# Moving the transposed negative row maxima from their staging tile into the query stacks in the attention phase, and the semaphores that guard the staging tile

A Trainium2 kernel in raw Bass, reviewed for correctness before it was run.

## The reference

~~~python
import numpy as np
import jax
import jax.numpy as jnp
def _softmax(x, axis=-1):
    return jax.nn.softmax(x, axis=axis)
def _gelu(x):
    return jax.nn.gelu(x, approximate=True)
def _silu(x):
    return jax.nn.silu(x)
def _sigmoid(x):
    return jax.nn.sigmoid(x)
def _layernorm(x, axis=-1, eps=1e-05):
    m = jnp.mean(x, axis=axis, keepdims=True)
    v = jnp.var(x, axis=axis, keepdims=True)
    return (x - m) / jnp.sqrt(v + eps)
def _scatter_add(tgt, idx, src, axis=0):
    return tgt.at[idx].add(src)
def _segment_sum(src, seg, n):
    return jax.ops.segment_sum(src, seg, n)
kernel_name = 'mk_macaron_d1_jaxref_r8_6a0c5b'
def setup_inputs(seed: int=0):
    np.random.seed(seed)
    _w = jnp.asarray
    def _L0_attn_setup():
        import jax, jax.numpy as jnp
        import numpy as np
        D_MODEL = 128
        NUM_HEADS = 16
        HEAD_DIM = D_MODEL // NUM_HEADS
        key = jax.random.key(seed)
        ks = jax.random.split(key, 9)
        B, S = (2, 256)
        s = 1.0 / np.sqrt(D_MODEL)
        return {'x': jax.random.normal(ks[0], (B, S, D_MODEL), dtype=jnp.float32), 'Wq': jax.random.normal(ks[1], (D_MODEL, D_MODEL), dtype=jnp.float32) * s, 'bq': jnp.zeros((D_MODEL,), dtype=jnp.float32), 'Wk': jax.random.normal(ks[2], (D_MODEL, D_MODEL), dtype=jnp.float32) * s, 'bk': jnp.zeros((D_MODEL,), dtype=jnp.float32), 'Wv': jax.random.normal(ks[3], (D_MODEL, D_MODEL), dtype=jnp.float32) * s, 'bv': jnp.zeros((D_MODEL,), dtype=jnp.float32), 'Wo': jax.random.normal(ks[4], (D_MODEL, D_MODEL), dtype=jnp.float32) * s, 'bo': jnp.zeros((D_MODEL,), dtype=jnp.float32)}
    _L0_attn_in = _L0_attn_setup()
    def _L0_ffn_setup():
        import jax, jax.numpy as jnp
        import numpy as np
        D_MODEL, D_FF, N_EXPERTS, TOP_K = (128, 512, 8, 2)
        BATCH, SEQ = (2, 256)
        key = jax.random.key(seed)
        ks = jax.random.split(key, 10)
        s = 0.02
        return {'x': jax.random.normal(ks[0], (BATCH, SEQ, D_MODEL), jnp.float32), 'Wg': jax.random.normal(ks[1], (D_MODEL, N_EXPERTS), jnp.float32) * s, 'W1': jax.random.normal(ks[2], (N_EXPERTS, D_MODEL, D_FF), jnp.float32) * s, 'b1': jnp.zeros((N_EXPERTS, D_FF), jnp.float32), 'W2': jax.random.normal(ks[3], (N_EXPERTS, D_FF, D_MODEL), jnp.float32) * s, 'b2': jnp.zeros((N_EXPERTS, D_MODEL), jnp.float32), 'Ws1': jax.random.normal(ks[4], (D_MODEL, D_FF), jnp.float32) * s, 'bs1': jnp.zeros((D_FF,), jnp.float32), 'Ws2': jax.random.normal(ks[5], (D_FF, D_MODEL), jnp.float32) * s, 'bs2': jnp.zeros((D_MODEL,), jnp.float32)}
    _L0_ffn_in = _L0_ffn_setup()
    _d = {'L0_attn_x': _L0_attn_in['x'], 'L0_attn_Wq': _L0_attn_in['Wq'], 'L0_attn_bq': _L0_attn_in['bq'], 'L0_attn_Wk': _L0_attn_in['Wk'], 'L0_attn_bk': _L0_attn_in['bk'], 'L0_attn_Wv': _L0_attn_in['Wv'], 'L0_attn_bv': _L0_attn_in['bv'], 'L0_attn_Wo': _L0_attn_in['Wo'], 'L0_attn_bo': _L0_attn_in['bo'], 'L0_ffn_Wg': _L0_ffn_in['Wg'], 'L0_ffn_W1': _L0_ffn_in['W1'], 'L0_ffn_b1': _L0_ffn_in['b1'], 'L0_ffn_W2': _L0_ffn_in['W2'], 'L0_ffn_b2': _L0_ffn_in['b2'], 'L0_ffn_Ws1': _L0_ffn_in['Ws1'], 'L0_ffn_bs1': _L0_ffn_in['bs1'], 'L0_ffn_Ws2': _L0_ffn_in['Ws2'], 'L0_ffn_bs2': _L0_ffn_in['bs2']}
    _x0 = _d['L0_attn_x']
    _d['L0_attn_x'] = jax.random.normal(jax.random.fold_in(jax.random.key(seed), 1), (8, 512, 128), dtype=_x0.dtype)
    del _x0
    return _d
def reference(L0_attn_x, L0_attn_Wq, L0_attn_bq, L0_attn_Wk, L0_attn_bk, L0_attn_Wv, L0_attn_bv, L0_attn_Wo, L0_attn_bo, L0_ffn_Wg, L0_ffn_W1, L0_ffn_b1, L0_ffn_W2, L0_ffn_b2, L0_ffn_Ws1, L0_ffn_bs1, L0_ffn_Ws2, L0_ffn_bs2):
    def _L0_attn_ref(x, Wq, bq, Wk, bk, Wv, bv, Wo, bo):
        import jax, jax.numpy as jnp
        import numpy as np
        D_MODEL = 128
        NUM_HEADS = 16
        HEAD_DIM = D_MODEL // NUM_HEADS
        B, S, _ = x.shape
        def heads(y):
            return y.reshape(B, S, NUM_HEADS, HEAD_DIM).transpose(0, 2, 1, 3)
        Q = heads(x @ Wq + bq)
        K = heads(x @ Wk + bk)
        V = heads(x @ Wv + bv)
        scale = 1.0 / np.sqrt(HEAD_DIM).astype(np.float32)
        scores = jnp.einsum('bhqd,bhkd->bhqk', Q, K) * scale
        attn = jax.nn.softmax(scores, axis=-1)
        ctx = jnp.einsum('bhqk,bhkd->bhqd', attn, V)
        ctx = ctx.transpose(0, 2, 1, 3).reshape(B, S, D_MODEL)
        return ctx @ Wo + bo
    def _L0_ffn_ref(x, Wg, W1, b1, W2, b2, Ws1, bs1, Ws2, bs2):
        import jax, jax.numpy as jnp
        import numpy as np
        D_MODEL, D_FF, N_EXPERTS, TOP_K = (128, 512, 8, 2)
        BATCH, SEQ = (2, 256)
        B, S, D = x.shape
        xf = x.reshape(B * S, D)
        T = B * S
        logits = xf @ Wg
        top_vals, top_idx = jax.lax.top_k(logits, TOP_K)
        top_w = jax.nn.softmax(top_vals, axis=-1)
        combine = jnp.zeros((T, N_EXPERTS), x.dtype).at[jnp.arange(T)[:, None], top_idx].add(top_w)
        h = jax.nn.relu(jnp.einsum('td,edf->tef', xf, W1) + b1)
        sparse = jnp.einsum('te,tef,efd->td', combine, h, W2)
        sparse = sparse + combine @ b2
        shared = jax.nn.relu(xf @ Ws1 + bs1) @ Ws2 + bs2
        out = sparse + shared
        return out.reshape(B, S, D)
    x = L0_attn_x
    x = x + 0.5 * _L0_ffn_ref(_layernorm(x, axis=-1), L0_ffn_Wg, L0_ffn_W1, L0_ffn_b1, L0_ffn_W2, L0_ffn_b2, L0_ffn_Ws1, L0_ffn_bs1, L0_ffn_Ws2, L0_ffn_bs2)
    x = x + _L0_attn_ref(_layernorm(x, axis=-1), L0_attn_Wq, L0_attn_bq, L0_attn_Wk, L0_attn_bk, L0_attn_Wv, L0_attn_bv, L0_attn_Wo, L0_attn_bo)
    x = x + 0.5 * _L0_ffn_ref(_layernorm(x, axis=-1), L0_ffn_Wg, L0_ffn_W1, L0_ffn_b1, L0_ffn_W2, L0_ffn_b2, L0_ffn_Ws1, L0_ffn_bs1, L0_ffn_Ws2, L0_ffn_bs2)
    return x
_drawn_inputs = setup_inputs
def setup_inputs(seed=0):
    import zlib
    import numpy as np
    out = dict(_drawn_inputs(seed))
    spreads = {'L0_attn_bq': (0.0, 0.724),
     'L0_attn_bk': (0.0, 0.8),
     'L0_attn_bv': (0.0, 0.1),
     'L0_attn_bo': (0.0, 0.1),
     'L0_ffn_b1': (0.0, 0.38),
     'L0_ffn_b2': (0.0, 0.1),
     'L0_ffn_bs1': (0.0, 0.281),
     'L0_ffn_bs2': (0.0, 0.1)}
    factors = {}
    for name, (base, spread) in spreads.items():
        noise = np.random.default_rng([zlib.crc32(name.encode()), seed]).standard_normal(out[name].shape)
        drawn = base * np.exp(spread * noise) if base else spread * noise
        out[name] = jnp.asarray(drawn.astype(out[name].dtype))
    for name, factor in factors.items():
        out[name] = (out[name] * factor).astype(out[name].dtype)
    return out
~~~

## The kernel before

This version passed the check below.

Parts that the change does not touch are left out, as marked.

~~~python
from contextlib import ExitStack
import concourse.bass as bass
from concourse import mybir
F32 = mybir.dt.float32
F32R = mybir.dt.float32r
BF16 = mybir.dt.bfloat16
U32 = mybir.dt.uint32
I32 = mybir.dt.int32
ALU = mybir.AluOpType
ACT = mybir.ActivationFunctionType
AX = mybir.AxisListType
P = 128
def wait(eng, sem, value):
    if not isinstance(value, int) or value > 0:
        eng.wait_ge(sem, value)
def exists(k, count):
    return not isinstance(k, int) or 0 <= k < count
def steps(eng, first, last, loop_from, loop_to, body):
    for k in range(first, loop_from):
        body(k, k % 2, k // 2)
    if loop_to > loop_from:
        with eng.Fori(loop_from // 2, loop_to // 2) as i:
            for par in range(2):
                body(i * 2 + par, par, i)
    for k in range(loop_to, last):
        body(k, k % 2, k // 2)
def macaron(nc, x_in, Wq, bq, Wk, bk, Wv, bv, Wo, bo, Wg, W1, b1, W2, b2, Ws1, bs1, Ws2, bs2, out):
    BATCH, SEQ, D = x_in.shape
    E, _, F = W1.shape
    H = 16
    HD = D // H
    SCALE = 1.0 / float(HD) ** 0.5
    TOP = 2
    T = BATCH * SEQ
    NT = T // P
    QT = SEQ // P
    BLK = 512
    SUB = BLK // P
    FC = F // P
    NSH = T // BLK
    NEX = TOP * T // BLK + E
    REGION = T + BLK
    PAD = E * REGION
    PAD_BLOCKS = NEX - TOP * T // BLK
    ROWS = PAD + PAD_BLOCKS * BLK
    LOGBLK = BLK.bit_length() - 1
    G = 4
    R = H // G
    RP = P // R
    assert D == P and SEQ == BLK and E == 8 and G * R == H
    x_rows = x_in.rearrange("b s d -> (b s) d")
    out_rows = out.rearrange("b s d -> (b s) d")
    xs = nc.dram_tensor("sorted_rows", (ROWS, D), F32, kind="Internal").ap()
    ys = nc.dram_tensor("expert_rows", (NEX * BLK, D), F32, kind="Internal").ap()
    HK = 3 * HD
    q_dram, k_dram = [[nc.dram_tensor(f"{n}_stacks_{par}", (H, HK, SEQ), F32, kind="Internal").ap()
                       for par in range(2)] for n in ("q", "k")]
    zero_rows = xs[PAD:PAD + BLK, :]
    nmax_dram = [nc.dram_tensor(f"neg_max_{g}", (R * 2, QT * P), F32, kind="Internal").ap() for g in range(G)]
    ctx = ExitStack()
    with ctx:
        def sb(name, shape, dt=F32):
            return ctx.enter_context(nc.sbuf_tensor("sb_" + name, shape, dt))
        def sem(name):
            return ctx.enter_context(nc.semaphore(name))
        def sem2(name):
            return [sem(f"{name}_{i}") for i in range(2)]
        ident = sb("ident", [P, P])
        ones_bf = sb("ones_bf", [P, P], BF16)
        before_bf = sb("before_bf", [P, P], BF16)
        iota_e = sb("iota_e", [P, E])
        iota_b = sb("iota_b", [1, NEX])
        neg_half = sb("neg_half", [P, QT])
        scan_one = sb("scan_one", [P, E]); region_start = sb("region_start", [P, E])
        wq = sb("wq", [P, D]); wk = sb("wk", [P, D]); wv = sb("wv", [P, D]); wo = sb("wo", [P, D])
        bq_col = sb("bq_col", [P, 1]); bk_col = sb("bk_col", [P, 1]); bqs_col = sb("bqs_col", [P, 1])
        bv_col = sb("bv_col", [P, 1]); bo_rows = sb("bo_rows", [P, D])
        wg = sb("wg", [P, E]); wg_hi = sb("wg_hi", [P, E], F32R); wg_lo = sb("wg_lo", [P, E], F32R)
        b1_col = sb("b1_col", [P, E * FC]); b2_col = sb("b2_col", [P, E])
        bs1_col = sb("bs1_col", [P, FC]); bs2_col = sb("bs2_col", [P, 1])
        X = sb("X", [P, NT, D])
        xn = sb("xn", [P, NT, D])
        bn = sb("bn", [P, 2, 2, QT, 6]); mv = sb("mv", [P, 2, 2, QT, 2])
        vare = sb("vare", [P, 2, QT]); rstd = sb("rstd", [P, 2, 2, QT])
        xT = sb("xT", [P, 2 * NSH, BLK], F32R)
        xT_hi, xT_lo = xT[:, 0:NSH, :], xT[:, NSH:2 * NSH, :]
        logits = sb("logits", [P, QT, E]); top_v = sb("top_v", [P, QT, E]); top_i = sb("top_i", [P, QT, E], U32)
        top_f = sb("top_f", [P, NT, 2]); gap = sb("gap", [P, NT]); gate = sb("gate", [P, 2, NT])
        hot = sb("hot", [P, QT, 2, E]); hot_bf = sb("hot_bf", [P, QT, E], BF16)
        next_row = sb("next_row", [P, E])
        row = sb("row", [P, QT, E]); row_f = sb("row_f", [P, NT, 2])
        row_i = sb("row_i", [P, NT, 2], U32); result_i = sb("result_i", [P, NT, 2], U32)
        shift = sb("shift", [P, E])
        size = sb("size", [P, E]); size_i = sb("size_i", [1, E], I32)
        blocks_i = sb("blocks_i", [P, E], I32); blocks = sb("blocks", [P, E]); blocks_upto = sb("blocks_upto", [P, E])
        unused = sb("unused", [1, E]); blk_cmp = sb("blk_cmp", [1, NEX, E]); blk_f = sb("blk_f", [1, NEX])
        blk_e = sb("blk_e", [1, NEX], I32); blk_at = sb("blk_at", [1, NEX], I32)
# ... lines 98 to 112 left out
        of_expert = picked[:, :, :, :, :].rearrange("p a b c d -> p (a b c d)")[:, 0:NT * 2 * E]\
            .rearrange("p (t e) -> p t e", e=E)
        q_st = xb
        k_st = xT[:, :, :].rearrange("p (g r) n -> p g r n", r=R)
        MAX_ROW = R * HK
        v_st = sb("v_st", [P, 2, QT, G * R, RP])
        qk_hi = sb("qk_hi", [P, 2, SEQ], F32R); qk_lo = sb("qk_lo", [P, 2, SEQ], F32R)
        xnT = sb("xnT", [P, SEQ])
        RING = 8
        probs = sb("probs", [P, RING, SEQ])
        ctx_raw = sb("ctx_raw", [P, SEQ]); rden = sb("rden", [P, QT, R])
        ctx_n = sb("ctx_n", [P, QT, D]); ctxT = sb("ctxT", [P, SEQ])
        nmax = sb("nmax", [P, 2, R, QT]); nmax_parts = sb("nmax_parts", [P, 2, R, 2, QT])
        nmaxT = sb("nmaxT", [R * 2 * QT, P], F32R)
        bank = ctx.enter_context(nc.psum_tensor("banks", [P, 8, BLK], F32))
        const_in = sem("const_in"); aside = sem("aside"); x_first = sem("x_first"); x_loaded = sem("x_loaded")
        wg_in = sem("wg_in"); wg_parts = sem("wg_parts")
        pool_const = sem("pool_const"); dve_const = sem("dve_const"); pads_zero = sem("pads_zero")
        out_done = sem("out_done")
        def sems(tag, names):
            return {n: sem(f"{n}_{tag}") for n in names.split()}
        rt, sh, ex = [], [], []
        for f in range(2):
            s = sems(f"route{f}", "stats mv var rstd xn xT_ps xT_hi xT_lo logit_ps logits maths hot count_ps counted "
                                  "rows results gap exp blk filled combined")
            s["picked"] = sem2(f"picked_{f}"); s["scattered"] = sem2(f"scattered_{f}")
            rt.append(s)
            for kind, group in (("shared", sh), ("expert", ex)):
                s = sems(f"{kind}{f}", "h_ps relu h_hi h_lo h_used yT rows_ps rows")
                if kind == "expert":
                    s |= sems(f"{kind}{f}", "w1_hi w1_lo w2_hi w2_lo x_ps x_hi x_lo")
                    s["loaded"] = sem2(f"loaded_{kind}{f}")
                    s["stored"] = sem2(f"stored_{kind}{f}")
                group.append(s)
        at = sems("att", "init biased stats mv var rstd xn nmax_parts s_ps s_read st_ps probs pv_ps ctx_raw rden "
                         "nmaxT_ps nmaxT turn_ps turned ctxT_ps ctxT o_ps added v_ps v xT_ps xT q_ps q k_ps k "
                         "qk_z qk_hi")
        kept = sem("kept")
        nmax_out = sem("nmax_out")
        nmax_in = sem2("nmax_in")
        qk_out = sem("qk_out"); stack_const = sem("stack_const")
        stack_in = sem2("stack_in")
        block = ctx.enter_context(nc.Block())
        def alone(eng):
            eng.sem_inc(aside, 1)
        H_BANK, O_BANK, T_BANK, Y_BANK = 0, 4, 6, 7
        AHEAD = 2
        def pe_turn(pe, s, t, rows, to):
            for j in range(SUB):
                mm = pe.transpose(to[:, j * P:(j + 1) * P], rows[:, j, :], ident[:, :])
            mm.then_inc(s["xT_ps"], 1)
        def pe_turn_all(pe, s, before):
            pe.wait_ge(before["rows"], NEX)
            for t in range(NSH):
                pe.wait_ge(s["xT_lo"], NSH + t - 1)
                pe_turn(pe, s, t, xn[:, SUB * t:SUB * (t + 1), :], bank[:, t % 2, :])
            pe.wait_ge(s["xT_lo"], 2 * NSH)
        def pe_logits(pe, s, o, xT_hi, xT_lo):
            for j in range(SUB):
                oj, xh, xl = o[:, j * E:(j + 1) * E], xT_hi[:, j * P:(j + 1) * P], xT_lo[:, j * P:(j + 1) * P]
                pe.matmul(oj, xh, wg_hi[:, :], start=True, stop=False)
                pe.matmul(oj, xh, wg_lo[:, :], start=False, stop=False)
                mm = pe.matmul(oj, xl, wg_hi[:, :], start=False, stop=True)
            mm.then_inc(s["logit_ps"], 1)
        def pe_count(pe, s, o):
            for j in range(QT):
                for i in range(j):
                    pe.matmul(o[:, j * E:(j + 1) * E], ones_bf[:, :], hot_bf[:, i, :], start=i == 0, stop=False)
                pe.matmul(o[:, j * E:(j + 1) * E], before_bf[:, :], hot_bf[:, j, :], start=j == 0, stop=True)
            for j in range(QT):
                mm = pe.matmul(o[:, QT * E:(QT + 1) * E], ones_bf[:, :], hot_bf[:, j, :], start=j == 0, stop=j == QT - 1)
            mm.then_inc(s["count_ps"], 1)
        def pe_route(pe):
            s = rt[0]
            o = bank[:, T_BANK, :]
            def beside(k, place):
                b = k + AHEAD
                if b >= NSH:
                    return
                if place == 0:
                    pe.wait_ge(s["xn"], SUB * (b + 1))
                    wait(pe, s["counted"], b)
                    pe_turn(pe, s, b, xn[:, SUB * b:SUB * (b + 1), :], o)
                elif place == 1:
# ... lines 197 to 206 left out
        def pe_blocks(pe, s, count, routed, beside=None):
# ... lines 208 to 211 left out
            def turn_x(k, par, half):
                pe.wait_ge(s["loaded"][par], 48 * (half + 1))
                wait(pe, s["x_lo"], k)
                for j in range(SUB):
                    mm = pe.transpose(bank[:, T_BANK, j * P:(j + 1) * P], x_rows_sb[:, par, j, :], ident[:, :])
                mm.then_inc(s["x_ps"], 1)
            def hidden(k, par, c):
# ... lines 219 to 223 left out
                else:
# ... lines 225 to 228 left out
                    xl = xT_lo[:, at_k, :].rearrange("p o n -> p (o n)")
                wait(pe, s["h_lo"], FC * (k - 1) + c + 1)
                product(bank[:, H_BANK + c, :], wh, wl, xh, xl, True, True).then_inc(s["h_ps"], 1)
            def output(k, par, c):
# ... lines 233 to 238 left out
                if c == 0:
                    wait(pe, s["yT"], k - 1)
                pe.wait_ge(s["h_lo"], FC * k + c + 1)
                product(bank[:, O_BANK + par, :], wh, wl, h_hi[:, c, :], h_lo[:, c, :],
                        c == 0, c == FC - 1).then_inc(s["h_used"], 1)
            def turn_y(k, par):
                pe.wait_ge(s["yT"], k + 1)
                wait(pe, s["rows"], k)
                for j in range(SUB):
                    mm = pe.transpose(bank[:, Y_BANK, j * P:(j + 1) * P], yT[:, par, j * P:(j + 1) * P], ident[:, :])
# ... lines 249 to 277 left out
        def act_blocks(act, s, f, count, routed, beside=None):
# ... lines 279 to 281 left out
            def x_hi(k, par):
                act.wait_ge(s["x_ps"], k + 1)
                wait(act, s["h_ps"], FC * (k - 1))
                act.activation(xb_hi[:, par, :], bank[:, T_BANK, :], ACT.Copy).then_inc(s["x_hi"], 1)
            def relu(k, c, e):
# ... lines 287 to 290 left out
            def hi(k, c):
                act.wait_ge(s["relu"], FC * k + c + 1)
                wait(act, s["h_used"], FC * (k - 1) + c + 1)
                act.activation(h_hi[:, c, :], bank[:, H_BANK + c, :], ACT.Copy).then_inc(s["h_hi"], 1)
            def y(k, par):
                e = expert(k) if routed else None
                bias = bs2_col[:, 0:1] if e is None else b2_col[:, bass.ds(e, 1)]
                act.wait_ge(s["h_used"], FC * (k + 1))
                wait(act, s["rows_ps"], k - 1)
                act.activation(yT[:, par, :], bank[:, O_BANK + par, :], ACT.Identity, bias=bias)\
                   .then_inc(s["yT"], 1)
# ... lines 302 to 317 left out
        def tile(k, j=0):
            return slice(k + j, k + j + 1) if isinstance(k, int) else bass.ds(k + j, 1)
        def kind(s):
            return 1 if s is at else 0
        def entry(b):
            return slice(b * QT, (b + 1) * QT) if isinstance(b, int) else bass.ds(b * QT, QT)
        def dve_stats(dve, s, t, par, j):
            if j == 0:
                alone(dve)
            dve.bn_stats(bn[:, kind(s), par, j, :], X[:, tile(t * QT, j), :].rearrange("p o d -> p (o d)"))\
               .then_inc(s["stats"], 1)
        def dve_aggregate(dve, s, t, par):
            dve.wait_ge(s["stats"], QT * (t + 1))
            wait(dve, s["xn"], QT * (t - 1))
            alone(dve)
            for j in range(QT):
                dve.bn_aggr(mv[:, kind(s), par, j, :], bn[:, kind(s), par, j, :]).then_inc(s["mv"], 1)
        def pool_rstd(pool, s, t, par):
            k = kind(s)
            pool.wait_ge(s["mv"], QT * (t + 1))
            wait(pool, s["rstd"], t)
            pool.tensor_scalar(vare[:, k, :], mv[:, k, par, :, 1], 1e-5, None, ALU.add).then_inc(s["var"], 1)
            pool.wait_ge(s["var"], t + 1)
            pool.tensor_tensor(rstd[:, k, par, :], vare[:, k, :], neg_half[:, :], ALU.pow).then_inc(s["rstd"], 1)
        def dve_norm(dve, s, t, par, to, j):
            k = kind(s)
            if j == 0:
                dve.wait_ge(s["rstd"], t + 1)
            dve.tensor_scalar(to[:, j, :], X[:, tile(t * QT, j), :].rearrange("p o d -> p (o d)"),
                              mv[:, k, par, j, 0:1], rstd[:, k, par, j:j + 1], ALU.subtract, ALU.mult)\
               .then_inc(s["xn"], 1)
        def wide(ap, n, axis):
            shape = list(ap.shape)
            return ap.unsqueeze(axis).to_broadcast(shape[:axis] + [n] + shape[axis:])
        TOP_STEPS, MATHS = 6, 2 * QT + 6
        MATHS_ALL, BLOCK_STEPS = MATHS * NSH, 12
        def dve_top(dve, s, b, o, i):
# ... lines 355 to 358 left out
            elif i == 1:
                dve.wait_ge(s["logits"], b + 1)
                alone(dve)
                for j in range(QT):
                    dve.max(top_v[:, j, :], logits[:, j, :]).then_inc(s["maths"], 1)
            elif i == 2:
                dve.wait_ge(s["maths"], done + QT)
                alone(dve)
                for j in range(QT):
                    dve.max_index(top_i[:, j, :], top_v[:, j, :], logits[:, j, :]).then_inc(s["maths"], 1)
# ... lines 369 to 380 left out
        PLACE_STEPS = 4
# ... lines 382 to 503 left out
        def dve_blocks(dve, s, count, routed, beside=None):
            def w1(k, par, half):
                dve.wait_ge(s["loaded"][par], 48 * (half + 1))
                wait(dve, s["h_ps"], FC * (k - 1))
                dve.tensor_copy(w1_hi[:, par, :, :], w1_raw[:, par, :].rearrange("d (p c) -> d c p", c=FC))\
                   .then_inc(s["w1_hi"], 1)
            def w2(k, par, half):
                dve.wait_ge(s["loaded"][par], 48 * (half + 1))
                wait(dve, s["h_used"], FC * (k - 1))
                dve.tensor_copy(w2_hi[:, par, :, :].rearrange("p c d -> p (c d)"), w2_raw[:, par, :])\
                   .then_inc(s["w2_hi"], 1)
# ... lines 515 to 522 left out
            def rows(k, par, half):
                dve.wait_ge(s["rows_ps"], k + 1)
                if routed:
                    wait(dve, s["stored"][par], 16 * half)
                    dve.tensor_copy(y_rows[:, par, :, :].rearrange("p s d -> p (s d)"), bank[:, Y_BANK, :])\
                       .then_inc(s["rows"], 1)
# ... lines 529 to 533 left out
            def combine(k, b, par, half):
                wait(dve, s["rows"], k - 1)
                for i in range(2 * QT):
                    dve_combine(dve, rt[1], b, par, half, i)
# ... lines 538 to 573 left out
        def pool_scatter(pool, f, b, rows):
# ... lines 575 to 578 left out
            for t in range(QT):
                for j in range(2):
                    pool.indirect_dma_start(xs, bass.IndirectOffsetOnAxis(ap=row_i[:, QT * b + t, j:j + 1], axis=0),
                                            rows[:, t, :], None).then_inc(s["scattered"][b % 2], 16)
        def pool_route(pool):
# ... lines 584 to 615 left out
        def pool_gather(pool, f, t):
            s = rt[f]
            if t == 0:
                pool.wait_ge(s["results"], 1)
                for par in range(2):
                    pool.wait_ge(ex[f]["stored"][par], 16 * NEX // 2)
            wait(pool, s["combined"], 2 * QT * (t - 1))
            for j in range(QT):
                for e in range(2):
                    pool.indirect_dma_start(picked[:, t % 2, j, e, :], None, ys,
                                            bass.IndirectOffsetOnAxis(ap=result_i[:, QT * t + j, e:e + 1], axis=0))\
                        .then_inc(s["picked"][t % 2], 16)
        def sp_blocks(sp, s, f, count):
            def load(k, par, half):
                at_k = slice(k, k + 1) if isinstance(k, int) else bass.ds(k, 1)
                e = sp.value_load(blk_e[0:1, at_k], min_val=0, max_val=E - 1)
                rows_k = bass.ds(sp.value_load(blk_at[0:1, at_k], min_val=0, max_val=ROWS // BLK - 1) * BLK, BLK)
                wait(sp, s["w1_lo"], k - 1)
                wait(sp, s["w2_lo"], k - 1)
                wait(sp, s["x_ps"], k - 1)
                alone(sp)
                sp.dma_start(w1_raw[:, par, :], W1[bass.ds(e, 1), :, :].rearrange("o d f -> (o d) f"))\
                  .then_inc(s["loaded"][par], 16)
# ... lines 639 to 642 left out
            def store(k, par):
                rows_k = slice(k * BLK, (k + 1) * BLK) if isinstance(k, int) else bass.ds(k * BLK, BLK)
                sp.wait_ge(s["rows"], k + 1)
                alone(sp)
                sp.dma_start(ys[rows_k, :].rearrange("(s p) d -> p s d", p=P), y_rows[:, par, :, :])\
                  .then_inc(s["stored"][par], 16)
# ... lines 649 to 662 left out
        FIRST_ROUND, ROUNDS = -2, BATCH + 2
        ST_BANK, S_BANK, CTX_BANK, MISC_BANK = 0, 2, 6, 7
        STEPS = G * QT * R
        MISC = {2: ("logit", -2, 0), 6: ("nmaxT", 0, 1), 10: ("turn", -1, G - 1), 14: ("ctxT", -1, 0),
                18: ("o", -1, 0), 22: ("nmaxT", 0, 2), 26: ("turn", 0, 0), 28: ("v", 1, 0), 31: ("xT", 2, 0),
                35: ("q", 2, 0), 39: ("nmaxT", 0, 3), 43: ("turn", 0, 1), 46: ("k", 2, 0), 50: ("count", -2, 0),
                54: ("nmaxT", 1, 0), 58: ("turn", 0, 2), 62: ("rT", -1, 0)}
        for name, (made, read) in dict(rT=("xT_ps", "xT_lo"), logit=("logit_ps", "logits"),
                                       count=("count_ps", "counted")).items():
            at[name + "_ps"], at[name] = rt[1][made], rt[1][read]
        READ = {"rT": "rT", "logit": "logit", "count": "count", "nmaxT": "nmaxT", "turn": "turned", "ctxT": "ctxT", "o": "added", "v": "v", "xT": "xT", "q": "q", "k": "k"}
        def number(what, b, g):
            return G * b + g + 1 if what in ("nmaxT", "turn") else b + 1
        def present(t, what, db, g):
            return exists(t + db, BATCH)
# ... lines 678 to 689 left out
        def entry_ahead(t, j):
            ahead = j + 2 * QT * R
            return t + ahead // STEPS, ahead % STEPS
        def heads(ap, r, rows):
            return ap[RP * r:RP * r + rows]
        def pe_attention(pe):
            def scores(b, j):
# ... lines 697 to 699 left out
                if j % 2 == 0:
                    wait(pe, at["s_read"], STEPS // 2 * b + j // 2 - 1)
                mm = pe.matmul(bank[:, S_BANK + j % 4, :], q_st[:, g, qt * P:(qt + 1) * P], k_st[:, g, r, :],
                               start=True, stop=True)
                if j % 2:
                    mm.then_inc(at["s_ps"], 1)
            def scores_t(b, s):
                g, kt, r = s // (QT * R), s // R % QT, s % R
                if s % (QT * R) == 0:
                    pe.wait_ge(nmax_in[g % 2], 16 * (G // 2 * b + g // 2 + 1))
                wait(pe, at["probs"], STEPS * b + s - 1)
                pe.matmul(bank[:, ST_BANK + s % 2, :], k_st[:, g, r, kt * P:(kt + 1) * P],
                          q_st[:, g, :], start=True, stop=True).then_inc(at["st_ps"], 1)
            def context(b, par, q):
                g, kt = q // QT, q % QT
# ... lines 715 to 717 left out
                if kt == 0:
                    wait(pe, at["ctx_raw"], G * b + g)
                for r in range(R):
                    mm = pe.matmul(heads(bank, r, RP)[:, CTX_BANK, :], v_st[:, par, kt, g * R + r, :],
                                   probs[:, (R * q + r) % RING, :], start=kt == 0, stop=kt == QT - 1)
                mm.then_inc(at["pv_ps"], 1)
            def misc(t, par, step):
# ... lines 725 to 736 left out
                if what == "count":
                    pe.wait_ge(rt[1]["hot"], b + 1)
                    return pe_count(pe, rt[1], o)
                if what == "nmaxT":
                    pe.wait_ge(at["nmax_parts"], 2 * (G * b + g + 1))
                    mm = pe.transpose(o[0:2 * R * QT, 0:P],
# ... lines 743 to 786 left out
        LOOP = (2, BATCH - 2)
        QK_PARTS = 2 * 3
        STACK_CONSTS = R
        def act_attention(act):
            def prob(b, s):
                act.wait_ge(at["st_ps"], STEPS * b + s + 1)
                wait(act, at["pv_ps"], G * QT * b + s // R - 1)
                act.activation(probs[:, s % RING, :], bank[:, ST_BANK + s % 2, :], ACT.Exp).then_inc(at["probs"], 1)
            def context_out(b, g):
                act.wait_ge(at["pv_ps"], QT * (G * b + g + 1))
                wait(act, at["turn_ps"], G * b + g)
                act.activation(ctx_raw[:, :], bank[:, CTX_BANK, :], ACT.Copy).then_inc(at["ctx_raw"], 1)
            def misc(t, par, half, step):
# ... lines 800 to 817 left out
            def qk_parts(t, step):
# ... lines 819 to 821 left out
                if what in ("q", "k"):
                    i = 0 if what == "q" else 1
                    act.wait_ge(at["qk_z"], 2 * b + i + 1)
                    wait(act, qk_out, 16 * QK_PARTS * b)
                    act.activation(qk_hi[:, i, :], m, ACT.Copy).then_inc(at["qk_hi"], 1)
            def round_(t, par, half):
# ... lines 828 to 832 left out
                    if exists(t, BATCH):
                        prob(t, s)
                    if s in MISC and MISC[s][0] in ("ctxT", "v", "xT", "q", "k", "rT") and present(t, *MISC[s]):
                        misc(t, par, half, s)
                    if s - 1 in MISC and present(t, *MISC[s - 1]):
                        qk_parts(t, s - 1)
            steps(act, FIRST_ROUND, ROUNDS, LOOP[0], LOOP[1], round_)
        TOP_AT, PLACE_AT = (5, 8, 12, 14, 17), (53, 55, 57)
        def dve_attention(dve):
            def maxima(b, j):
                g, qt, r = j // (QT * R), j // R % QT, j % R
                dve.wait_ge(at["s_ps"], STEPS // 2 * b + j // 2 + 1)
                slot2 = S_BANK + j % 4 - 1
                dve.tensor_reduce(nmax[:, g % 2, r - 1:r + 1, qt], bank[:, slot2:slot2 + 2, :],
                                  AX.X, ALU.max, negate=True).then_inc(at["s_read"], 1)
            def max_parts(b, g):
                n = G * b + g
                hi, lo = nmax_parts[:, g % 2, :, 0, :], nmax_parts[:, g % 2, :, 1, :]
                dve.wait_ge(at["s_read"], 2 * QT * (n + 1))
                wait(dve, at["nmaxT_ps"], n - 1)
                dve.tensor_copy(hi.bitcast(F32R), nmax[:, g % 2, :, :]).then_inc(at["nmax_parts"], 1)
                dve.wait_ge(at["nmax_parts"], 2 * n + 1)
                dve.tensor_tensor(lo.bitcast(F32R), nmax[:, g % 2, :, :], hi, ALU.subtract)\
                   .then_inc(at["nmax_parts"], 1)
            def misc(t, par, half, step):
                what, db, g = MISC[step]
                b = t + db
                m = bank[:, MISC_BANK, :]
                if what == "rT":
                    dve.wait_ge(rt[1]["xT_hi"], b + 1)
                    dve.tensor_tensor(xrT_lo, m, xrT_hi.bitcast(F32), ALU.subtract).then_inc(rt[1]["xT_lo"], 1)
                elif what == "logit":
                    dve_top(dve, rt[1], b, m, 0)
                elif what == "count":
                    dve_place(dve, rt[1], b, m, 0)
                elif what == "nmaxT":
                    n = G * b + g
                    dve.wait_ge(at["nmaxT_ps"], n + 1)
                    wait(dve, nmax_out, 16 * n)
                    dve.tensor_copy(nmaxT[:, :], m[0:2 * R * QT, 0:P]).then_inc(at["nmaxT"], 1)
                elif what == "turn":
                    n = G * b + g
                    mv4 = m.rearrange("p (q r c) -> p q r c", r=R, c=RP)
                    dve.wait_ge(at["turn_ps"], n + 1)
                    if g == 0:
                        wait(dve, at["ctxT_ps"], b)
                    dve.reciprocal(rden[:, :, :], mv4[:, :, :, HD]).then_inc(at["rden"], 1)
                    dve.wait_ge(at["rden"], n + 1)
                    dve.tensor_tensor(ctx_n[:, :, g * R * HD:(g + 1) * R * HD].rearrange("p q (r d) -> p q r d", d=HD),
                                      mv4[:, :, :, 0:HD],
                                      rden[:, :, :].unsqueeze(3).to_broadcast([P, QT, R, HD]),
                                      ALU.mult).then_inc(at["turned"], 1)
                elif what == "o":
                    dve.wait_ge(at["biased"], b + 1)
                    dve.wait_ge(at["o_ps"], b + 1)
                    at_b = slice(b * QT, (b + 1) * QT) if isinstance(b, int) else bass.ds(b * QT, QT)
                    dve.tensor_tensor(X[:, at_b, :], m.rearrange("p (q d) -> p q d", d=D), X[:, at_b, :],
                                      ALU.add).then_inc(at["added"], 1)
                elif what in ("q", "k"):
                    i = 0 if what == "q" else 1
                    dve.wait_ge(at["qk_hi"], 2 * b + i + 1)
                    dve.tensor_tensor(qk_lo[:, i, :], m, qk_hi[:, i, :].bitcast(F32), ALU.subtract)\
                       .then_inc(at[what], 1)
            def round_(t, par, half):
                for s in range(STEPS):
                    if exists(t + 2, BATCH):
                        if s % 2 and s < 4 * QT:
                            dve_combine(dve, rt[0], t + 2, par, half + 1, s // 2)
                        if 4 * QT < s <= 5 * QT:
                            dve_stats(dve, at, t + 2, par, s - 4 * QT - 1)
                        if s == 5 * QT + 1:
                            dve_aggregate(dve, at, t + 2, par)
                        if 26 <= s < 26 + QT:
                            dve_norm(dve, at, t + 2, par, xa[:, par, :, :], s - 26)
                    if exists(t - 1, BATCH):
                        if s % 2 and 33 <= s < 33 + 2 * QT:
                            if s == 33:
# ... lines 910 to 923 left out
                    if s % 4 in (0, 3):
                        j = s - 1 if s % 4 == 0 else s - 2
                        ahead, of = entry_ahead(t, j)
                        if exists(ahead, BATCH):
                            maxima(ahead, of)
                            if of % (QT * R) == QT * R - 1:
                                max_parts(ahead, of // (QT * R))
                    if s in MISC and MISC[s][0] in ("nmaxT", "turn", "o", "q", "k", "rT", "logit", "count") and present(t, *MISC[s]):
                        misc(t, par, half, s)
            steps(dve, FIRST_ROUND, ROUNDS, LOOP[0], LOOP[1], round_)
        def pool_attention(pool):
            pool_gather(pool, 0, 0)
            for t in range(FIRST_ROUND, ROUNDS):
                if t > FIRST_ROUND and t + 3 < BATCH:
                    pool_gather(pool, 0, t + 3)
                if t + 2 < BATCH:
                    pool_rstd(pool, at, t + 2, t % 2)
                    x = X[:, QT * (t + 2):QT * (t + 3), :]
                    pool.wait_ge(at["xn"], QT * (t + 3))
                    pool.tensor_tensor(x, x, bo_rows[:, :].unsqueeze(1).to_broadcast([P, QT, D]), ALU.add)\
                        .then_inc(at["biased"], 1)
                if t == FIRST_ROUND:
                    pool_gather(pool, 0, t + 3)
                if 0 <= t - 1 < BATCH:
                    pool_rstd(pool, rt[1], t - 1, (t - 1) % 2)
                if 0 <= t - 2:
                    pool_scatter(pool, 1, t - 2, xr[:, t % 2, :, :])
                    pool.tensor_copy(xn[:, QT * (t - 2):QT * (t - 1), :], xr[:, t % 2, :, :]).then_inc(kept, 1)
        def sp_attention(sp):
            def stack(b, par, g):
                if g == 0:
                    sp.wait_ge(qk_out, 16 * QK_PARTS * (b + 1))
                    alone(sp)
                if not isinstance(b, int) or b > 0:
                    sp.wait_ge(at["st_ps"], STEPS * (b - 1) + QT * R * (g + 1))
                    alone(sp)
                elif g >= 2:
                    sp.wait_ge(at["s_ps"], QT * R // 2 * (g - 2) + 1)
                sp.dma_start(q_st[0:MAX_ROW, g, :].bitcast(F32),
                             q_dram[par][R * g:R * (g + 1)].rearrange("r x n -> (r x) n")).then_inc(stack_in[g % 2], 16)
                sp.dma_start(q_st[MAX_ROW:P, g, :].bitcast(F32),
                             zero_rows[0:(P - MAX_ROW) * SEQ // D, :].rearrange("(p a) d -> p (a d)", p=P - MAX_ROW))\
                  .then_inc(stack_in[g % 2], 16)
                for r in range(R):
                    sp.dma_start(k_st[HK * r:HK * (r + 1), g, r, :].bitcast(F32), k_dram[par][R * g + r])\
                      .then_inc(stack_in[g % 2], 16)
            def maxima(b, g):
                n = G * b + g
                sp.wait_ge(at["nmaxT"], n + 1)
                alone(sp)
                sp.dma_start(nmax_dram[g].rearrange("a (q p) -> (a q) p", p=P), nmaxT[:, :].bitcast(F32))\
                  .then_inc(nmax_out, 16)
                sp.wait_ge(nmax_out, 16 * (n + 1))
                alone(sp)
                sp.dma_start(q_st[MAX_ROW:MAX_ROW + 2 * R, g, :].bitcast(F32), nmax_dram[g]).then_inc(nmax_in[g % 2], 16)
            def parts(b, par):
                for i, (what, to, order) in enumerate((("q", q_dram[par], (qk_hi, qk_hi, qk_lo)),
                                                       ("k", k_dram[par], (qk_lo, qk_hi, qk_hi)))):
                    sp.wait_ge(at[what], b + 1)
                    alone(sp)
                    for x in range(3):
                        sp.dma_start(to[:, HD * x:HD * (x + 1), :], order[x][:, i, :].bitcast(F32)).then_inc(qk_out, 16)
            def round_(t, par, half):
                for g in range(G):
                    b, of = (t, g + 3) if g == 0 else (t + 1, g - 1)
                    if exists(b, BATCH):
                        stack(b, par if g == 0 else 1 - par, of)
                    b, of = (t, g + 1) if g + 1 < G else (t + 1, 0)
                    if exists(b, BATCH):
                        maxima(b, of)
                if exists(t + 2, BATCH):
                    parts(t + 2, par)
            sp.wait_ge(at["init"], G + 2)
            for r in range(R):
                row = MAX_ROW + 2 * r
                sp.dma_start(k_st[row:row + 2, :, r, :].bitcast(F32), probs[0:2 * G, 4, :])\
                  .then_inc(stack_const, 16)
            steps(sp, FIRST_ROUND, ROUNDS, LOOP[0], LOOP[1], round_)
        @block.sync
        def _(sp):
            first = QT * P
            sp.dma_start(X[:, 0:QT, :], x_rows[0:first, :].rearrange("(t p) d -> p t d", p=P)).then_inc(x_first, 16)
            sp.dma_start(wg[:, :], Wg).then_inc(wg_in, 16)
            sp.dma_start(X[:, QT:NT, :], x_rows[first:T, :].rearrange("(t p) d -> p t d", p=P)).then_inc(x_loaded, 16)
            column = lambda v: v.rearrange("(p o) -> p o", o=1)
            loads = [(ws1_raw, Ws1), (ws2_raw, Ws2.rearrange("(p c) d -> p (c d)", c=FC)),
                     (bs1_col[:, :], bs1.rearrange("(p c) -> p c", c=FC)), (bs2_col[:, :], column(bs2)),
                     (b1_col[:, :].rearrange("p (e c) -> p e c", c=FC), b1.rearrange("e (p c) -> p e c", c=FC)),
                     (b2_col[:, :], b2.rearrange("e d -> d e")),
                     (wq[:, :], Wq), (wk[:, :], Wk), (wv[:, :], Wv), (wo[:, :], Wo),
                     (bq_col[:, :], column(bq)), (bk_col[:, :], column(bk)), (bv_col[:, :], column(bv)),
                     (bo_rows[:, :], bo.unsqueeze(0).to_broadcast([P, D]))]
            assert len(loads) == LOADS
# ... lines 1017 to 1103 left out
LOADS = 14
POOL_CONSTS = 7
DVE_CONSTS = 10
_INS = ["L0_attn_x", "L0_attn_Wq", "L0_attn_bq", "L0_attn_Wk", "L0_attn_bk", "L0_attn_Wv", "L0_attn_bv",
        "L0_attn_Wo", "L0_attn_bo", "L0_ffn_Wg", "L0_ffn_W1", "L0_ffn_b1", "L0_ffn_W2", "L0_ffn_b2",
        "L0_ffn_Ws1", "L0_ffn_bs1", "L0_ffn_Ws2", "L0_ffn_bs2"]
def kernel(**inputs):
# ... lines 1111 to 1116 left out
    for name in _INS:
        a = _np.ascontiguousarray(inputs[name])
        arrays[f"in_{name}_dram"] = a
        args.append(nc.dram_tensor(f"in_{name}_dram", a.shape, _mybir.dt.from_np(a.dtype), kind="ExternalInput").ap())
    shape = inputs["L0_attn_x"].shape
    args.append(nc.dram_tensor("out_0_dram", shape, _mybir.dt.float32, kind="ExternalOutput").ap())
# ... lines 1123 to 1126 left out
~~~

## The change

The negated row maxima of each head group are transposed into `nmaxT`, a tile of 32 partitions by 128 columns, and must land as 8 rows of 512 in the query stack `q_st`, so that the second score product subtracts them. The earlier version went through a DRAM scratch tensor with two DMAs and a wait between them. This version makes one SBUF-to-SBUF DMA do the reshape, drops the scratch tensor and `nmax_out`, and lets the Vector engine reuse `nmaxT` once the previous group's DMA has signalled on `nmax_in`.

~~~diff
--- before.py
+++ after.py
@@ -55,9 +55,8 @@
     HK = 3 * HD
     q_dram, k_dram = [[nc.dram_tensor(f"{n}_stacks_{par}", (H, HK, SEQ), F32, kind="Internal").ap()
                        for par in range(2)] for n in ("q", "k")]
     zero_rows = xs[PAD:PAD + BLK, :]
-    nmax_dram = [nc.dram_tensor(f"neg_max_{g}", (R * 2, QT * P), F32, kind="Internal").ap() for g in range(G)]
     ctx = ExitStack()
     with ctx:
         def sb(name, shape, dt=F32):
             return ctx.enter_context(nc.sbuf_tensor("sb_" + name, shape, dt))
@@ -147,9 +146,8 @@
         at = sems("att", "init biased stats mv var rstd xn nmax_parts s_ps s_read st_ps probs pv_ps ctx_raw rden "
                          "nmaxT_ps nmaxT turn_ps turned ctxT_ps ctxT o_ps added v_ps v xT_ps xT q_ps q k_ps k "
                          "qk_z qk_hi")
         kept = sem("kept")
-        nmax_out = sem("nmax_out")
         nmax_in = sem2("nmax_in")
         qk_out = sem("qk_out"); stack_const = sem("stack_const")
         stack_in = sem2("stack_in")
         block = ctx.enter_context(nc.Block())
@@ -867,9 +865,9 @@
                     dve_place(dve, rt[1], b, m, 0)
                 elif what == "nmaxT":
                     n = G * b + g
                     dve.wait_ge(at["nmaxT_ps"], n + 1)
-                    wait(dve, nmax_out, 16 * n)
+                    wait(dve, nmax_in[1 - g % 2], 16 * (G // 2 * b + (g + 1) // 2))
                     dve.tensor_copy(nmaxT[:, :], m[0:2 * R * QT, 0:P]).then_inc(at["nmaxT"], 1)
                 elif what == "turn":
                     n = G * b + g
                     mv4 = m.rearrange("p (q r c) -> p q r c", r=R, c=RP)
@@ -970,13 +968,10 @@
             def maxima(b, g):
                 n = G * b + g
                 sp.wait_ge(at["nmaxT"], n + 1)
                 alone(sp)
-                sp.dma_start(nmax_dram[g].rearrange("a (q p) -> (a q) p", p=P), nmaxT[:, :].bitcast(F32))\
-                  .then_inc(nmax_out, 16)
-                sp.wait_ge(nmax_out, 16 * (n + 1))
-                alone(sp)
-                sp.dma_start(q_st[MAX_ROW:MAX_ROW + 2 * R, g, :].bitcast(F32), nmax_dram[g]).then_inc(nmax_in[g % 2], 16)
+                sp.dma_start(q_st[MAX_ROW:MAX_ROW + 2 * R, g, :].bitcast(F32), nmaxT[:, :].bitcast(F32))\
+                  .then_inc(nmax_in[g % 2], 16)
             def parts(b, par):
                 for i, (what, to, order) in enumerate((("q", q_dram[par], (qk_hi, qk_hi, qk_lo)),
                                                        ("k", k_dram[par], (qk_lo, qk_hi, qk_hi)))):
                     sp.wait_ge(at[what], b + 1)
~~~

## The check

The check is the build for the chip, then a run in the instruction-level simulator with its race detector on. The run must end, and the outputs must be finite and agree with the reference within bounds. The ways it can end:

A. it passes
B. a data race: two accesses to the same memory (SBUF, PSUM or DRAM) that nothing orders, a PSUM bank conflict among them
C. a semaphore race: a wait that different increments can meet, or an increment or clear that is not ordered with a wait and can change what the wait sees
D. deadlock or hang: instructions wait on each other for ever, whether the build finds the cycle, the simulator stops, or the run times out
E. NaN or inf turns up in an output or on the way
F. wrong values: finite, but they differ from the reference by more than the check allows
G. a read of memory that was never written or still holds another tile's data, or an access out of bounds
H. the build refuses the kernel: no space, an operand or instruction that the hardware rules do not allow, or a check of the builder such as low-precision accumulation
I. the chip stops the program with an error

## The review, before the run

**Shapes of the new DMA (least trusted).** The destination `q_st[MAX_ROW:MAX_ROW + 2 * R, g, :]` is [8, 512], on partitions 96 to 103. The source `nmaxT[:, :]` is [32, 128]. Both hold 4096 fp32 elements, but the shapes differ, so the builder must accept a reshaping copy.

The passing version already has one: `k_st[row:row + 2, :, r, :]` is [2, 4, 512] and is filled from `probs[0:2 * G, 4, :]`, which is [8, 512]. That copy is also SBUF to SBUF, and one side folds partitions that the other keeps in the free dimension. What is new is that the innermost runs differ, 128 against 512.

The Trainium skill's page "DMA: Bandwidth & Descriptors" warns of SBUF patterns whose later dims step partitions. Neither side is written that way here: each takes its partitions from dim 0. If the builder split the source into [8, 4, 128], the existing copy would need the same kind of split.

**Element order.** `nmax_parts` is laid out (r, hi/lo, qt), so `nmaxT` partition is (2r + x)·4 + qt and its column is p. Flat order gives destination row 2r + x and column qt·128 + p. The old DRAM view `"a (q p) -> (a q) p"` made the same mapping. Both sides are viewed as F32, so there is no cast on the SP queue.

**Reuse of `nmaxT` (single buffer).** DVE writes entry n = 4b + g and DMA n reads it. The write must follow DMA n-1, whose parity is 1 - g % 2. DMAs of that parity up to n-1:
- g=0: 2b odd ones; the wait is 16·2b.
- g=1: 2b+1 even ones; the wait is 16(2b+1).
- g=2: 2b+1 odd ones; the wait is 16(2b+1).
- g=3: 2b+2 even ones; the wait is 16(2b+2).

All four equal `16 * (G // 2 * b + (g + 1) // 2)`. At b=0, g=0 the value is the integer 0 and `wait` skips it. In the Fori rounds b is an expression, and the arithmetic has the same form as PE's existing `nmax_in` wait.

**Mixed increments on `nmax_in`.** SP issues DMA n only after `at["nmaxT"]` reaches n+1, and DVE gives that only after DMA n-1 completed. At most one of these DMAs is in flight, so no partial counts from two DMAs can satisfy a wait. Each parity semaphore still receives 16 per group, as PE's `pe.wait_ge(nmax_in[g % 2], ...)` expects.

**Rows of `q_st`.** `stack` first zeroes `q_st[MAX_ROW:P, g, :]`, and the first scores product reads those zeros.
- The new write comes after `nmaxT`, hence after `nmaxT_ps`, `nmax_parts` and `s_read` at 2·QT·(n+1). Every first product of the group is therefore read, and the zero DMA is long complete.
- `scores_t` waits on `nmax_in` before reading.
- The next batch's zeroing waits on `st_ps` for the same group, which follows that PE wait.

None of this relied on `nmax_out`.

**Deadlock.** DVE's wait for entry n used to need SP to reach `maxima` n-1, and it still does. SP's order of `stack` and `maxima` is unchanged, and SP now has one fewer blocking wait. No cycle is added.

**Leftover names.** No shown line still uses `nmax_out` or `nmax_dram`. The hidden lines are untouched by the diff, and a stray use there would stop the build.

**Completion.** The last DMA is awaited by PE before the last group's `scores_t`, so nothing is left in flight. Splitting 8 against 32 allows k=8 engines, and the total increment is still 16.

**Numerics and initialisation.** The same hi/lo values reach the same rows. All 32 partitions of `nmaxT` are written by `m[0:2 * R * QT, 0:P]` before each DMA.

Chances: A 0.85, B 0.02, C 0.01, D 0.01, E 0.01, F 0.03, G 0.01, H 0.05, I 0.01.

Forecast: A.

## The result

The version passed the check.

## Which parts matter

Each of these was run through the same check:

- the change without its part at lines 151 to 151 (from `nmax_out = sem("nmax_out")`) of the kernel before: passed the check

## Why

With `G = 4`, `R = 4`, `QT = 4` and `HK = 24`, `nmaxT` is [32, 128] and `MAX_ROW` is 96. The destination is partitions 96 to 103 of `q_st`, 512 columns each. Both sides hold 4096 four-byte elements, and both are viewed as F32.

**Element order.** The old path wrote `nmaxT` through `nmax_dram[g].rearrange("a (q p) -> (a q) p", p=P)` and read the scratch back as [8, 512]. Staging partition 4a + q, column p, therefore landed in row a, column 128q + p. A copy that walks both sides in flat order gives the same mapping without the scratch. `nmax_parts` supplies that order, since its axes after the parity are head, part and `qt`. With `qt` placed before the head, a direct copy would have permuted the maxima (not run). Whether the check would show that is open, since a shift that is the same for every key cancels in a softmax while the exponentials stay in range.

**Reuse of `nmaxT`.** Before entry n = 4b + g, DVE runs `wait(dve, nmax_in[1 - g % 2], 16 * (G // 2 * b + (g + 1) // 2))`. The DMAs of that parity up to n - 1 number 2b, 2b + 1, 2b + 1 and 2b + 2 for g = 0 to 3. The formula gives exactly these.

A count one too high would hang. On DVE this wait stands before the copy that increments `at["nmaxT"]`. On SP, `sp.wait_ge(at["nmaxT"], n + 1)` stands before DMA n, and DMA n + 1 comes later still. With `(g + 2) // 2`, entry 0 would wait for DMA 1, which cannot be issued until entries 0 and 1 are written (not run).

A count one too low, such as `g // 2`, would make this wait stop covering DMA n - 1 at g = 1 and g = 3. Whether that would be a race is not settled. PE waits for group n - 1 in `scores_t`. If PE runs `scores_t(t, s)` at step s, as ACT runs `prob(t, s)`, that wait stands at steps 0, 16, 32 and 48. The transposes of entry n stand at steps 6, 22, 39 and 54. In that case `nmaxT_ps` would already order the copy after DMA n - 1. The PE round body is among the lines left out.

**Counting on `nmax_in`.** SP issues DMA n after `nmaxT` reaches n + 1, and DVE gives that increment only after DMA n - 1 has finished. One such DMA is in flight at a time, so no wait is met by a mixture of two. Each group still adds 16 to `nmax_in[g % 2]`, which keeps PE's `16 * (G // 2 * b + g // 2 + 1)` right.

**Rows 96 to 103 of `q_st`.** The write follows `nmaxT_ps`, which follows `nmax_parts`, which follows `s_read` at `2 * QT * (n + 1)`. Each group has 16 products, read two at a time, so 8 reads cover them all. The first score product of the group no longer needs those rows as zeros. The next zeroing waits on `st_ps` for the same group, and PE's `nmax_in` wait precedes those products.

**The deleted semaphore.** With `nmax_out` still allocated and unused the version also passed, so removing the allocation is tidying. No run isolates the new wait, the DMA's shapes or the removed second wait.

## On a chip

The Trainium skill's page "DMA: Bandwidth & Descriptors" says the DGE takes an SBUF operand's partition from dim 0 alone, and nothing shown tells how the [32, 128] to [8, 512] copy is lowered, so its addressing on a chip stays open. By the same page, the queue would use 8 engines for slowest dims of 32 and 8 and raise the semaphore by 8 at once, without waiting for any data; the code's waits are for full multiples of 16 with one such DMA in flight.

## The review in hindsight

The forecast of A was right. Two steps decided it: the four-line count of earlier DMAs of the opposite parity against `16 * (G // 2 * b + (g + 1) // 2)`, and the check that flat order reproduces the old DRAM view's mapping. It also found the existing `k_st` copy from `probs`, which already joins a [2, 4, 512] side to an [8, 512] side. That gave a good reason to keep H low while still naming the DMA shapes as the least trusted place.

Two points are thinner than they read. The sentence "the zero DMA is long complete" depends on PE waiting for `stack_in` before the first products, and no printed line shows that wait. It should have been marked as resting on lines left out, although the change does not touch it.

The review also treated DVE's wait as what keeps `nmaxT` safe, without asking whether PE's own `nmax_in` wait in `scores_t` orders the next transpose as well. That affects how much hangs on the wait, and not the forecast.

## What to carry to other kernels

When a bounce through DRAM becomes one direct DMA, write out the old view's index map and compare it with the flat order of the two new sides. When the removed step's semaphore also guarded the reuse of a buffer, count the replacement's increments for every residue of the loop index: here a count one too high would make the producer wait for a DMA that itself waits for the producer. Check as well that only one DMA per semaphore is in flight, or that the wait is for the full total of those that are, because a DMA's partial increments say nothing about which bytes have landed, as the Trainium skill's page "DMA: Bandwidth & Descriptors" states.
